# A change to a kernel

A Trainium2 kernel in raw Bass for eight cores. Each change is traced through the code before it is run; then its result is given, and at the end why.

## The inputs

From the reference program:

~~~python
kernel_name = 'mk_flamingo_gated_d2_seqx_r4_15be9a'
~~~

The reference program's inputs, by name, type and shape, before any split over the cores:

~~~text
x: float32 [8, 256, 512]
fside_S2_0: float32 [256]
ctx_2048: float32 [8, 256, 512]
g_xattn: float32 [2]
g_ffn: float32 [2]
L0_xattn_k: float32 [32, 512]
L0_ffn_router_w: float32 [512, 16]
L0_ffn_router_b: float32 [16]
L0_ffn_expert_w: float32 [512, 512]
L0_ffn_expert_b: float32 [512]
L1_xattn_Wq: float32 [512, 512]
L1_xattn_bq: float32 [512]
L1_xattn_Wkv: float32 [512, 1024]
L1_xattn_bkv: float32 [1024]
L1_xattn_Wp: float32 [512, 512]
L1_xattn_bp: float32 [512]
L1_ffn_weight: float32 [512, 512]
L1_ffn_bias: float32 [512]
~~~

## The kernel

This version passes the check below. Parts that the changes do not touch are left out, as marked.

~~~python
from contextlib import ExitStack
import numpy as np
import concourse.bass as bass
from concourse import mybir
ALU = mybir.AluOpType
ACT = mybir.ActivationFunctionType
AX = mybir.AxisListType
F32 = mybir.dt.float32
F32R = mybir.dt.float32r
BF16 = mybir.dt.bfloat16
FP16 = mybir.dt.float16
I32 = mybir.dt.int32
I16 = mybir.dt.int16
P = 128
BATCH, SEQ, D = 8, 256, 512
TOK = BATCH * SEQ
NT = TOK // P
CORES = BATCH
NQ = SEQ // P
NC = D // P
# ... lines 21 to 39 left out
def allocate(nc, ctx):
# ... lines 41 to 43 left out
    m.x = sb("x", [P, NT, D])
    def place(first, tiles=1):
        return m.x[:, first:first + tiles, :].rearrange("p t n -> p (t n)")
    m.earlier_tile = place(2).rearrange("p (o h k) -> p o h k", o=2, h=2)
    m.keys_bias, m.keys_ones = place(3).bitcast(BF16)[0:3, 0:D], place(3).bitcast(BF16)[0:3, D:D + P]
# ... lines 49 to 51 left out
    m.q_int = place(13, 2).bitcast(BF16)[:, 0:3 * D].rearrange("p (h s d) -> p h s d", h=HEADS, s=3)
# ... lines 53 to 56 left out
    m.ternary = sb("ternary", [P, NC, D], BF16)
# ... lines 58 to 63 left out
    m.bits = sb("bits", [P, STEPS + 1, 4], I32)
# ... lines 65 to 78 left out
    m.cand = sb("cand", [P, 2, 4], I32)
    m.reached = sb("reached", [P, 3])
    m.digit = sb("digit", [P, 1])
    m.shifted = sb("shifted", [P, 1], I32)
# ... lines 83 to 97 left out
    m.c_stage = c[:, 0:C_BUFFERS * D].rearrange("p (u n) -> p u n", u=C_BUFFERS)
    m.xn_stage = c[:, 4096:4096 + GROUP * D].rearrange("p (u n) -> p u n", u=GROUP)
    m.skip_stage = c[:, 6144:6144 + GROUP * D].rearrange("p (u n) -> p u n", u=GROUP)
    m.norm_stage = c[:, 4096:6144].rearrange("p (u n) -> p u n", u=4)
    m.xT_stage, m.mix_stage = (c[:, at:at + 1024].rearrange("p (u n) -> p u n", u=2) for at in (6144, 7168))
    m.values = c.rearrange("p (t n) -> p t n", t=NT)
# ... lines 104 to 107 left out
    m.expert_rows = [a[:, 2048 + r * D:2048 + (r + 1) * D] for r in range(NQ)]
    m.b_e, m.b_q = (a[BIAS_ROW:BIAS_ROW + 1, i * D:(i + 1) * D] for i in range(2))
    after_values, after_keys = ([d[:, 2 * D * i + half * D:2 * D * i + (half + 1) * D] for i in range(NC)] for half in (1, 0))
# ... lines 111 to 118 left out
def allocate_parts(nc, m, ctx):
    m.kv_high, m.kv_low = (ctx.enter_context(nc.sbuf_tensor(f"sb_kv_{name}", [P, 2, CB * GW * GW], F32R))
                           for name in ("high", "low"))
    m.toeplitz_high, m.toeplitz_low = (ctx.enter_context(nc.sbuf_tensor(f"sb_toeplitz_{name}", [P, 2, D], F32R))
                                       for name in ("high", "low"))
def allocate_later(nc, m, ctx):
    def sb(name, shape, dt=F32):
        return ctx.enter_context(nc.sbuf_tensor(f"sb_{name}", shape, dt))
    c = m.region_c[:]
    m.v_int = [sb("v_first", [P, D], BF16)[:], *(c.bitcast(BF16)[:, t * D:(t + 1) * D] for t in range(1, NT))]
    m.choice = sb("choice", [P, 4, 2, P])
    m.v_top = sb("v_top", [P, D])
    work = sb("work", [P, 4096])[:]
    m.k_work = work[:, 1024:2048].rearrange("p (u n) -> p u n", u=2)
    m.k_work = [m.k_work[:, 0, :], m.k_work[:, 1, :], m.w_e[:, 1, :], m.w_e[:, 2, :]]
    m.k_int = work[:, 0:512].bitcast(I16).rearrange("p (u n) -> p u n", u=2)
    m.k_parts = work[:, 2048:3584].bitcast(BF16).rearrange("p (u h s d) -> p u h s d", u=2, h=HEADS, s=3)
    m.s_drained = work.rearrange("p (u n) -> p u n", u=2)
    m.k_amax = work[:, 3840:3840 + 6 * HEADS].rearrange("p (u n) -> p u n", u=2)
    m.rank = work[:, 3584:3840].rearrange("p (a k) -> p a k", a=2)
    choice = m.choice[:]
    m.scores = choice[:, 0].rearrange("p a k -> p (a k)").rearrange("p (t e) -> p t e", t=NT)
    m.scoresT, m.chosen, m.equal = choice[:, 1], choice[:, 2], choice[:, 3]
    m.q_work = m.w_e[:, 0, :]
# ... lines 143 to 150 stand in the diff
    m.keysT = [t.bitcast(BF16).rearrange("p (t h k) -> p t h k", t=NT // 2, h=HEADS)[0:3 * HD] for t in (keys[:], m.region_a[:])]
def by_tile(t):
    return t.rearrange("p (c t k) -> p c t k", c=NC, t=NT)
def by_group(t):
    return t.rearrange("p (cb h i) -> p cb h i", cb=CB, h=NG)
def load_and_transpose(nc, m, io, sem):
    x_loaded = [sem(f"x_loaded{i}") for i in range(NT // GROUP)]
    c_loaded = [sem(f"c_loaded{i}") for i in range(C_BUFFERS)]
    ident_loaded = sem("ident_loaded")
    gates_loaded = sem("gates_loaded")
    small_loaded = sem("small_loaded")
    stats_done = sem("stats_done")
    ln_step = sem("ln_step")
    rstd_ready = sem("rstd_ready")
    consts_ready = sem("consts_ready")
    gates_ready = sem("gates_ready")
    ident_copied = sem("ident_copied")
    xn_ready = sem("xn_ready")
    xT_done = sem("xT_done")
    cT_done = sem("cT_done")
    xT_taken = sem("xT_taken")
    cT_taken = sem("cT_taken")
    skip_products = sem("skip_products")
    skip_sums = sem("skip_sums")
    skip_ready = sem("skip_ready")
    skip_added = sem("skip_added")
    x_dram = io["x"].rearrange("b (s p) d -> p (b s) d", p=P)
    c_dram = io["ctx_2048"].rearrange("b (s p) d -> (b s) p d", p=P)
    gating = [
        (m.gates[:, 0:2], io["g_xattn"].partition_broadcast(P)),
        (m.gates[:, 2:4], io["g_ffn"].partition_broadcast(P)),
        (m.skip_w[:], io["fside_S2_0"]),
        (m.same_group[:], io["same_group"]),
    ]
    smalls = [
        (m.same_expert[:], io["same_expert"]),
        (m.tile_of[:], io["tile_of"]),
        (m.bits[:], io["bits"].partition_broadcast(P)),
        (m.router_w[:], io["L0_ffn_router_w"].rearrange("(c p) n -> p c n", p=P)),
        (m.router_b[:], io["L0_ffn_router_b"].partition_broadcast(P)),
# ... lines 191 to 196 left out
    with nc.Block() as block:
        @block.sync
        def _(sp):
            def load_x(g):
                tiles = slice(GROUP * g, GROUP * (g + 1))
                sp.dma_start(m.x[:, tiles, :], x_dram[:, tiles, :]).then_inc(x_loaded[g], 16)
            def load_c(t):
                u = t % C_BUFFERS
                sp.dma_start(m.c_stage[:, u, :], c_dram[t]).then_inc(c_loaded[u], 16)
            sp.dma_start(m.ident[:], io["identity"]).then_inc(ident_loaded, 16)
            load_x(0)
            for dst, src in gating:
                sp.dma_start(dst, src).then_inc(gates_loaded, 16)
# ... lines 210 to 216 left out
            for dst, src in smalls:
                sp.dma_start(dst, src).then_inc(small_loaded, 16)
            for t in range(C_BUFFERS, NT):
                sp.wait_ge(cT_done, t - C_BUFFERS + 1)
                sp.wait_ge(skip_ready, t - C_BUFFERS + 1)
                load_c(t)
            for u in range(2):
                sp.dma_start(m.toeplitz[:, u, :], io["k_toeplitz"][u]).then_inc(m.toeplitz_loaded[u], 16)
        @block.vector
        def _(dve):
            def moments(g):
# ... lines 228 to 236 left out
                nc.vector.tensor_scalar(m.var_eps[:, tiles], m.mean_var[:, tiles, 1], LN_EPS, None, ALU.add).then_inc(ln_step, 1)
# ... lines 238 to 268 left out
        def _(pool):
# ... lines 270 to 276 left out
            def skip_add(t):
                pool.wait_ge(skip_ready, t + 1)
                nc.gpsimd.tensor_tensor(m.x[:, t, :], m.x[:, t, :], m.skip_stage[:, t % GROUP, :], ALU.add).then_inc(skip_added, 1)
# ... lines 280 to 326 left out
        def _(act):
# ... lines 328 to 330 left out
            nc.scalar.copy(m.ident16[:], m.ident[:]).then_inc(ident_copied, 1)
            nc.scalar.copy(m.identb[:], m.ident[:]).then_inc(ident_copied, 1)
# ... lines 333 to 341 left out
            def take(t, done, rowsT, bank, taken):
                act.wait_ge(done, t + 1)
                nc.scalar.copy(rowsT[:, :, t, :], ps[:, bank + t % TURNS, :].rearrange("p (c k) -> p c k", c=NC)).then_inc(taken, 1)
# ... lines 345 to 354 left out
def convolve(nc, m, io, sem):
# ... lines 356 to 381 left out
    with nc.Block() as block:
        @block.sync
        def _(sp):
            sp.dma_start(m.w_kv, io["L1_xattn_Wkv"].rearrange("(c p) n -> p c n", p=P)).then_inc(m.w_kv_loaded, 16)
            for g in range(2, NG):
                sp.wait_ge(toeplitz_low, g - 1)
                sp.dma_start(m.toeplitz[:, g % 2, :], io["k_toeplitz"][g]).then_inc(toeplitz_loaded[g % 2], 16)
        @block.scalar
        def _(act):
            for g in range(NG):
# ... lines 392 to 395 left out
                nc.scalar.copy(m.toeplitz_high[:, u, :], m.toeplitz[:, u, :]).then_inc(toeplitz_high, 1)
                for lo, hi in parts(g):
# ... lines 398 to 401 left out
                    nc.scalar.copy(m.kv_high[:, u, lo * WIDE:hi * WIDE], m.kv[:, u, lo * WIDE:hi * WIDE]).then_inc(kv_high, 1)
# ... lines 403 to 441 left out
        def _(dve):
# ... lines 443 to 456 left out
            def finish():
                g = NG - 1
                dve.wait_ge(mixed, g)
                for n in range(NC):
                    cbs, chunk = slice(CHUNK * n, CHUNK * (n + 1)), slice(WIDE * n, WIDE * (n + 1))
                    z = m.z[:, chunk].rearrange("p (cb j i) -> p cb j i", cb=CHUNK, i=GW)
                    y = m.psum[:, NC * (g % 2) + n, :].rearrange("p (cb j i) -> p cb j i", cb=CHUNK, i=GW)
                    dve.wait_ge(last_conv_done, n + 1)
                    nc.vector.tensor_tensor(z, y, c[:, cbs, g, :].unsqueeze(2).to_broadcast([P, CHUNK, GW, GW]), ALU.mult).then_inc(last_gated, 1)
                    dve.wait_ge(last_gated, n + 1)
                    nc.vector.tensor_reduce(out[:, cbs, g, :], z, AX.X, ALU.add).then_inc(mixed, 1)
            def gate(g):
                dve.wait_ge(conv_done, g + 1)
                if g:
                    dve.wait_ge(mixed, g)
                y = m.psum[:, NC * (g % 2):NC * (g % 2) + NC, :].rearrange("p c n -> p (c n)")
                nc.vector.tensor_tensor(four(m.z), four(y), c[:, :, g, :].unsqueeze(2).to_broadcast([P, CB, GW, GW]),
                                        ALU.mult).then_inc(gated, 1)
            def mix(g):
                dve.wait_ge(gated, g + 1)
                nc.vector.tensor_reduce(out[:, :, g, :], four(m.z), AX.X, ALU.add).then_inc(mixed, 1)
            start()
            split(1)
            for g in range(NG - 1):
                gate(g)
                if g + 2 < NG:
                    split(g + 2)
                mix(g)
# ... lines 485 to 490 stand in the diff
    tern_pe = sem("ternary_sum_done")
    query_loaded = m.query_loaded
    later_loaded = m.later_loaded
    staged = sem("mixed_staged")
    mixT_back = sem("mixT_back")
    mix_added = sem("mix_added")
    norm_stats = sem("norm_stats")
    rstd1_ready = sem("rstd1_ready")
    normed = sem("normed")
    normT_done = sem("normT_done")
    normT_taken = sem("normT_taken")
    logits_done = sem("logits_done")
    logits_taken = sem("logits_taken")
    route_step = sem("route_step")
    exp_done = sem("exp_done")
    scoresT_done = sem("scoresT_done")
    count_ready = sem("count_ready")
    total_done = sem("total_done")
    digit_step = sem("digit_step")
    cand_ready = sem("cand_ready")
    choose_step = sem("choose_step")
    choose_pe = sem("choose_pe")
    keys_done = sem("keys_done")
    values_done = sem("values_done")
# ... lines 515 to 517 left out
    values_taken = sem("values_taken")
# ... lines 519 to 523 left out
    magnitudes_ready = sem("magnitudes_ready")
# ... lines 525 to 527 left out
    v_step = sem("v_step")
# ... lines 529 to 533 left out
    v_rounded = m.v_rounded
    experts_done = sem("experts_done")
    ps = m.psum
    mixT, cT = by_tile(m.mixT), by_tile(m.cT)
    flat = m.scores.rearrange("p t e -> p (t e)")
    heads = [P, HEADS, HD]
    KEYS, VALUES = ps[:, 0:2, :], ps[:, 2:4, :]
    EXPERTS = ps[:, 4:4 + NQ, :]
    kTb, spare_kTb = (ps[0:3 * HD, at:at + 2, :].rearrange("p b n -> p (b n)").bitcast(BF16).rearrange("p (h k) -> p h k", h=HEADS)
                      for at in (4, 2))
    ROWS, LOGITS = ps[:, 6, :], ps[:, 7, 0:NT * NE].rearrange("p (t e) -> p t e", t=NT)
    TOTAL, COUNTS, EARLIER, WEIGHTS = (ps[:, 7, NT * NE + at:NT * NE + at + n] for at, n in ((0, 3), (3, 3), (6, 2), (8, NT)))
    SUM = KEYS[:, 0, 0:1]
    TURNED = [ps[:, bank, :] for bank in (6, 4, 5)]
    TURNS = len(TURNED)
    K_BUFFERS = len(m.k_work)
    amax, k_scale, k_inv = ([m.k_amax[:, u, i * HEADS:(i + 1) * HEADS] for u in range(2)] for i in range(3))
    VALUE_BEATS, BEATS = 2 * NT, 4 * NT
    PER = 2
    MIX, ROUTE = range(0, NT // PER), range(NT // PER, 2 * NT // PER)
    TERNARY = [ROUTE.start + i for i in (1, 3, 4, 5)]
    SOFTMAX = ROUTE.stop
    SCORES = SOFTMAX + 1
    SPACING = 2
# ... lines 558 to 565 stand in the diff
    ROUND = [VALUE_BEATS + 7 + 2 * (FIRST_BESIDE + max(SCALED_THERE.index(t) for t in (2 * g, 2 * g + 1) if t in SCALED_THERE)) for g in range(NT // 2)]
    LAST, SPARED = NT - 1, NT - 2
    END = BEATS + 10
    ORDER = [*range(NQ, NT), *range(NQ)]
    EARLY = 10
    def by_head(t):
        return t.rearrange("p (h d) -> p h d", h=HEADS)
    def over_head(t):
        return t.unsqueeze(2).to_broadcast(heads)
    def xT(i):
        return m.own_T[:, ORDER[i], :] if ORDER[i] < NQ else m.xT_stage[:, i % 2, :]
    def steps_at(b, half):
        step, rest = divmod(2 * (b - SCORES) + half, SPACING)
        return [step] if rest == 0 and 0 <= step < STEPS else []
    def keys_of(t):
        return m.keysT[t // (NT // 2)][:, t % (NT // 2), :, :]
    def key_turn(b):
        return (b - VALUE_BEATS) // 2
    def round_values(dve, g):
        dve.wait_ge(v_rows_ready, 1)
        tiles = (2 * g, 2 * g + 1)
        for t in tiles:
            if t in SCALED_HERE:
                nc.vector.tensor_tensor(m.values[:, t, :], m.values[:, t, :], m.v_top[:], ALU.mult).then_inc(scaled_here, 1)
        for t in tiles:
            if t in SCALED_HERE:
                dve.wait_ge(scaled_here, SCALED_HERE.index(t) + 1)
            else:
                dve.wait_ge(scaled_there, SCALED_THERE.index(t) + 1)
            if t:
                dve.wait_ge(v_rounded, t)
# ... lines 597 to 603 stand in the diff
        sp.wait_ge(staged, NT)
        sp.dma_start(m.w_e, io["L0_ffn_expert_w"].rearrange("(c p) n -> p c n", p=P)).then_inc(m.experts_loaded, 16)
        sp.dma_start(m.b_e, io["L0_ffn_expert_b"].unsqueeze(0)).then_inc(m.experts_loaded, 16)
        sp.dma_start(m.earlier_tile, io["earlier_tile"]).then_inc(chain_loaded, 16)
        sp.dma_start(m.b_p, io["L1_xattn_bp"].partition_broadcast(P)).then_inc(query_loaded, 16)
        sp.dma_start(m.b_f, io["L1_ffn_bias"].partition_broadcast(P)).then_inc(query_loaded, 16)
        sp.dma_start(m.w_q, io["L1_xattn_Wq"].rearrange("(c p) n -> p c n", p=P)).then_inc(query_loaded, 16)
        sp.dma_start(m.b_q, io["L1_xattn_bq"].unsqueeze(0)).then_inc(query_loaded, 16)
        sp.wait_ge(keys_done, NT)
        sp.dma_start(m.w_p, io["L1_xattn_Wp"].rearrange("(c p) n -> p c n", p=P)).then_inc(later_loaded, 16)
    def gpsimd(pool, tail):
# ... lines 615 to 620 stand in the diff
        def split_bias(given, rest, parts, loaded, step):
            pool.wait_ge(loaded, 16)
            nc.gpsimd.tensor_copy(parts[0], given).then_inc(step, 1)
            pool.wait_ge(step, 1)
            nc.gpsimd.tensor_tensor(rest, given, parts[0], ALU.subtract).then_inc(step, 1)
            pool.wait_ge(step, 2)
            nc.gpsimd.tensor_copy(parts[1], rest).then_inc(step, 1)
            pool.wait_ge(step, 3)
            nc.gpsimd.tensor_tensor(rest, rest, parts[1], ALU.subtract).then_inc(step, 1)
            pool.wait_ge(step, 4)
            nc.gpsimd.tensor_copy(parts[2], rest).then_inc(step, 1)
            pool.wait_ge(step, 5)
        def place_bias(rows, ones, parts, step):
            for n in (2, 1, 0):
                nc.gpsimd.tensor_copy(rows[0:n + 1], parts[n][0:n + 1]).then_inc(step, 1)
                pool.wait_ge(step, 8 - n)
            nc.gpsimd.memset(ones, 1.0).then_inc(step, 1)
        def split(t):
            k, parts = by_head(m.k_work[t % K_BUFFERS]), m.k_parts[:, t % 2]
            pool.wait_ge(k_high, 2 * t + 1)
            nc.gpsimd.tensor_tensor(k, k, parts[:, :, 0, :], ALU.subtract).then_inc(k_rest, 1)
            if 0 <= t - FIRST_BESIDE < len(SCALED_THERE):
# ... lines 643 to 648 stand in the diff
                deviations(slice(0, EARLY), 2 * EARLY + 2)
            if b == MIX.stop - 1:
                deviations(slice(EARLY, NT), 2 * NT + 2)
            if b == SOFTMAX:
                pool.wait_ge(normed, NT - NQ)
# ... lines 654 to 659 stand in the diff
        def project(n, half):
            t, u = n % NT, n % 2
            if n < NT:
                out, column, done, taken = VALUES, D, values_done, values_taken
            else:
                out, column, done, taken = KEYS, 0, keys_done, keys_scaled
            if half == 0 and t >= 2:
                pe.wait_ge(taken, t - 1)
            for c in (2 * half, 2 * half + 1):
# ... lines 669 to 679 stand in the diff
            if t == LAST:
                pe.wait_ge(last_step, 4)
            else:
                pe.wait_ge(k_rest, 2 * t + 2)
            if t == SPARED:
                pe.wait_ge(values_taken, NT)
                turned = spare_kTb
            else:
                turned = kTb
                if t:
                    pe.wait_ge(keysT_taken, t if t < SPARED else SPARED)
            for h in range(HEADS):
                last = nc.tensor.transpose(turned[:, h, :], m.k_parts[:, t % 2, h, :, :].rearrange("p s d -> p (s d)"), m.identb[:])
            last.then_inc(keysT_done, 1)
        def back(r):
            pe.wait_ge(staged, r + 1)
            if r >= TURNS:
                pe.wait_ge(mix_added, r - TURNS + 1)
            for c in range(NC):
                last = nc.tensor.transpose(TURNED[r % TURNS][:, c * P:(c + 1) * P], m.mix_stage[:, r % 2, c * P:(c + 1) * P], m.ident[:])
            last.then_inc(mixT_back, 1)
        def norm_rows(i):
            pe.wait_ge(normed, i + 1)
            if i >= TURNS:
# ... lines 704 to 718 left out
        def turn_scores():
            pe.wait_ge(route_step, 5)
            for half in range(2):
                last = nc.tensor.transpose(ROWS[:, half * P:(half + 1) * P], flat[:, half * P:(half + 1) * P], m.ident[:])
# ... lines 723 to 734 left out
        def turn_range():
            pe.wait_ge(v_step, NT + 1)
            for c in range(NC):
                last = nc.tensor.transpose(ROWS[:, c * P:(c + 1) * P], m.v_top[:, c * P:(c + 1) * P], m.ident[:])
            last.then_inc(v_pe, 1)
        def spread_scales():
            pe.wait_ge(v_amax_step, 3 + NC)
            nc.tensor.matmul(ROWS, m.ones[:], m.v_top[:], start=True, stop=True).then_inc(v_pe, 1)
        def counts():
# ... lines 744 to 746 left out
            for half in range(2):
                for other in range(2):
                    last = nc.tensor.matmul(EARLIER[:, half:half + 1], m.earlier_tile[:, other, half, :], m.count[:, 2 + other:3 + other],
                                            start=(other == 0), stop=(other == 1))
            last.then_inc(choose_pe, 1)
        def weights():
            pe.wait_ge(choose_step, 11)
            for half in range(2):
                last = nc.tensor.matmul(WEIGHTS[:, 8 * half:8 * half + 8], m.chosen[:, half, :], m.tile_of[:], start=True, stop=True)
            last.then_inc(choose_pe, 1)
        pe.wait_ge(m.w_kv_loaded, 16)
        for b in range(END):
# ... lines 759 to 768 left out
            if b == RANGE + 1:
                turn_range()
            if b == RANGE + 5:
# ... lines 772 to 787 left out
    def vector(dve, tail):
# ... lines 789 to 793 left out
        def add_mixed(r):
            dve.wait_ge(mixT_back, r + 1)
            nc.vector.scalar_tensor_tensor(m.x[:, r, :], TURNED[r % TURNS], m.gates[:, 0:1], m.x[:, r, :],
                                           ALU.mult, ALU.add).then_inc(mix_added, 1)
# ... lines 798 to 800 left out
        def aggregate(tiles, counted):
# ... lines 802 to 805 left out
            nc.vector.tensor_scalar(m.var_eps[:, tiles.start:tiles.stop], m.mean_var[:, tiles.start:tiles.stop, 1],
                                    LN_EPS, None, ALU.add).then_inc(norm_stats, 1)
# ... lines 808 to 814 left out
        def softmax():
# ... lines 816 to 818 left out
            nc.vector.tensor_tensor(m.scores, LOGITS, m.router_b[:].unsqueeze(1).to_broadcast(shape), ALU.add).then_inc(logits_taken, 1)
# ... lines 820 to 824 left out
            nc.vector.tensor_reduce(whole, m.scores, AX.X, ALU.add).then_inc(route_step, 1)
# ... lines 826 to 833 left out
        def count(step):
            dve.wait_ge(cand_ready, step + 1)
            for j, reaching in enumerate((m.chosen, m.equal, m.rank)):
                nc.vector.tensor_scalar(reaching.rearrange("p a k -> p (a k)"), st, cands[:, step % 2, j:j + 1], None, ALU.is_ge, ALU.add,
                                        accum_out=m.count[:, 8 + j:9 + j]).then_inc(count_ready, 1)
        def decide(step):
            cand = m.cand[:, step % 2, 3:4].to_broadcast([P, 4])
            dve.wait_ge(total_done, step + 1)
            nc.vector.tensor_scalar(m.reached[:], TOTAL, CAP - 0.5, None, ALU.is_ge, ALU.add, accum_out=m.digit[:]).then_inc(digit_step, 1)
# ... lines 843 to 847 left out
        def search(b, half):
            for step in steps_at(b, half):
# ... lines 850 to 852 left out
        def choose():
            dve.wait_ge(cand_ready, STEPS + 1)
            nc.vector.tensor_scalar(eq, st, tau, None, ALU.is_equal).then_inc(choose_step, 1)
            nc.vector.tensor_scalar(ch, st, tau, None, ALU.is_gt, ALU.add, accum_out=m.count[:, 1:2]).then_inc(choose_step, 1)
            dve.wait_ge(choose_step, 2)
            nc.vector.tensor_reduce(m.count[:, 2:4], m.equal, AX.X, ALU.add).then_inc(choose_step, 1)
            for half in range(2):
                nc.vector.tensor_tensor_scan(m.rank[:, half, :], m.ones[:], m.equal[:, half, :], 0.0, ALU.mult, ALU.add).then_inc(choose_step, 1)
        def admit():
            room = m.count[:, 4:5]
            dve.wait_ge(choose_pe, 1)
            nc.vector.tensor_scalar(room, COUNTS[:, 0:1], -1.0, float(CAP), ALU.mult, ALU.add).then_inc(choose_step, 1)
# ... lines 865 to 867 left out
            for half, limit in enumerate((m.count[:, 5:6], m.count[:, 6:7])):
                nc.vector.scalar_tensor_tensor(m.rank[:, half, :], m.rank[:, half, :], limit, m.equal[:, half, :],
                                               ALU.is_le, ALU.mult).then_inc(choose_step, 1)
            dve.wait_ge(choose_step, 9)
            nc.vector.tensor_tensor(m.chosen, m.chosen, m.rank, ALU.add).then_inc(choose_step, 1)
# ... lines 873 to 878 left out
        def ternary(part):
            total, guarded, inverse = (m.tmp16[:, 2 * NT + i:2 * NT + i + 1] for i in range(3))
            if part == 0:
                dve.wait_ge(weight_loaded, 16)
                nc.vector.tensor_reduce(total, m.raw, AX.XY, ALU.add, apply_absolute_value=True).then_inc(tern, 1)
            if part == 1:
                dve.wait_ge(tern_pe, 1)
                nc.vector.tensor_scalar(m.ternary_scale[:], SUM, 1.0 / (D * D), None, ALU.mult).then_inc(tern, 1)
                dve.wait_ge(tern, 2)
                nc.vector.tensor_scalar(guarded, m.ternary_scale[:], 1e-10, None, ALU.add).then_inc(tern, 1)
# ... lines 889 to 891 left out
                nc.vector.tensor_scalar(m.quant, m.raw, inverse, MAGIC, ALU.mult, ALU.add).then_inc(tern, 1)
# ... lines 893 to 899 left out
            dve.wait_ge(keys_done, t + 1)
            nc.vector.tensor_reduce(amax[t % 2], by_head(KEYS[:, t % 2, :]), AX.X, ALU.max, apply_absolute_value=True).then_inc(k_scale_step, 1)
            dve.wait_ge(k_scale_step, 3 * t + 1)
            if t >= 2:
                dve.wait_ge(k_rescaled, t - 1)
            nc.vector.tensor_scalar(k_scale[t % 2], amax[t % 2], 1.0 / QMAX, GUARD, ALU.mult, ALU.max).then_inc(k_scale_step, 1)
            dve.wait_ge(k_scale_step, 3 * t + 2)
            nc.vector.reciprocal(k_inv[t % 2], k_scale[t % 2]).then_inc(k_scale_step, 1)
        def round_keys(t):
            k_int = by_head(m.k_int[:, t % 2, :])
            dve.wait_ge(k_scale_step, 3 * t + 3)
            nc.vector.tensor_tensor(k_int, by_head(KEYS[:, t % 2, :]), over_head(k_inv[t % 2]), ALU.mult).then_inc(keys_scaled, 1)
            if t >= K_BUFFERS:
                dve.wait_ge(k_rest, 2 * (t - K_BUFFERS) + 2)
            dve.wait_ge(keys_scaled, t + 1)
            nc.vector.tensor_tensor(by_head(m.k_work[t % K_BUFFERS]), k_int, over_head(k_scale[t % 2]), ALU.mult).then_inc(k_rescaled, 1)
        def split_last():
            k, parts = by_head(m.k_work[LAST % K_BUFFERS]), m.k_parts[:, LAST % 2]
            dve.wait_ge(k_rescaled, NT)
            dve.wait_ge(keysT_done, LAST - 1)
            nc.vector.tensor_copy(parts[:, :, 0, :], k).then_inc(last_step, 1)
            dve.wait_ge(last_step, 1)
            nc.vector.tensor_tensor(k, k, parts[:, :, 0, :], ALU.subtract).then_inc(last_step, 1)
            dve.wait_ge(last_step, 2)
# ... lines 924 to 936 stand in the diff
            nc.vector.tensor_reduce(v_amax, ROWS.rearrange("p (c k) -> p c k", c=NC), AX.X, ALU.max).then_inc(v_amax_step, 1)
            dve.wait_ge(v_amax_step, 1)
            nc.vector.tensor_scalar(v_scale, v_amax, 1.0 / QMAX, GUARD, ALU.mult, ALU.max).then_inc(v_amax_step, 1)
            dve.wait_ge(v_amax_step, 2)
            nc.vector.reciprocal(v_inv, v_scale).then_inc(v_amax_step, 1)
            dve.wait_ge(v_amax_step, 3)
            for c in range(NC):
# ... lines 944 to 950 stand in the diff
                    normalise(i)
            if b in MIX:
                for r in range(PER * b, PER * (b + 1)):
                    add_mixed(r)
                    if r:
                        moments(r - 1)
                if b == MIX.stop - 3:
                    aggregate(range(0, EARLY), 1)
                if b == MIX.stop - 1:
                    moments(NT - 1)
                    aggregate(range(EARLY, NT), EARLY + 1)
            if b in ROUTE:
                for i in range(PER * (b - ROUTE.start), PER * (b - ROUTE.start + 1)):
                    if i + 3 < NT:
                        normalise(i + 3)
            if b in TERNARY:
                ternary(TERNARY.index(b))
            if b == SOFTMAX:
                softmax()
            if b == SCORES:
                take_scores()
                count(0)
            search(b, 0)
            if b == CHOOSE:
                choose()
            if b == COUNT + 1:
                admit()
            if b == WEIGH:
# ... lines 979 to 988 stand in the diff
            if b % 2 == 0 and 0 <= key_turn(b) - 1 < NT:
                scale_keys(key_turn(b) - 1)
            if b % 2 and 0 <= key_turn(b) - 1 < NT:
                round_keys(key_turn(b) - 1)
            if b == BEATS + 1:
                split_last()
            if b == BEATS + 3:
                dve.wait_ge(keysT_done, SPARED + 1)
                nc.vector.tensor_copy(keys_of(SPARED), spare_kTb).then_inc(spared_taken, 1)
            if b == BEATS + 5:
                dve.wait_ge(keysT_done, NT)
                nc.vector.tensor_copy(keys_of(LAST)[:, HEADS // 2:, :], kTb[:, HEADS // 2:, :]).then_inc(spared_taken, 1)
            if b in ROUND:
                round_values(dve, ROUND.index(b))
    def scalar(act, tail):
        def stage_mixed(r):
# ... lines 1005 to 1014 stand in the diff
            nc.scalar.copy(xT(i), TURNED[(NT + i) % TURNS]).then_inc(normT_taken, 1)
        def high(t):
            act.wait_ge(k_rescaled, t + 1)
            if t >= 2:
                act.wait_ge(keysT_done, t - 1)
            nc.scalar.copy(m.k_parts[:, t % 2, :, 0, :], by_head(m.k_work[t % K_BUFFERS])).then_inc(k_high, 1)
        def middle(t):
            act.wait_ge(k_rest, 2 * t + 1)
            nc.scalar.copy(m.k_parts[:, t % 2, :, 1, :], by_head(m.k_work[t % K_BUFFERS])).then_inc(k_high, 1)
        def take_keys(t):
            act.wait_ge(keysT_done, t + 1)
            taken = HEADS // 2 if t == LAST else HEADS
            nc.scalar.copy(keys_of(t)[:, 0:taken, :], kTb[:, 0:taken, :]).then_inc(keysT_taken, 1)
        stage_mixed(0)
        stage_mixed(1)
        for b in range(END):
            if b in MIX:
                for r in range(PER * b + 2, min(PER * (b + 1) + 2, NT)):
                    stage_mixed(r)
            if b in ROUTE:
                for i in range(PER * (b - ROUTE.start), PER * (b - ROUTE.start + 1)):
                    take_normed(i)
            if b == SOFTMAX:
                act.wait_ge(route_step, 2)
                nc.scalar.activation(flat, flat, ACT.Exp).then_inc(exp_done, 1)
            if b == SCORES + 1:
# ... lines 1041 to 1048 stand in the diff
            for step in tail.get(b, ()):
                step()
            if b % 2 == 0 and 0 <= key_turn(b) - 2 < LAST:
                high(key_turn(b) - 2)
                middle(key_turn(b) - 2)
            if b % 2 and 0 <= key_turn(b) - 3 < NT and key_turn(b) - 3 != SPARED:
                take_keys(key_turn(b) - 3)
    programs.sync, programs.gpsimd, programs.tensor, programs.vector, programs.scalar = sync, gpsimd, tensor, vector, scalar
    programs.round_values, programs.ROUNDED = round_values, len(ROUND)
    programs.keys_scaled = keys_scaled
    programs.spared_taken, programs.tern = spared_taken, tern
    programs.WEIGH, programs.BEATS, programs.keysT_taken = WEIGH, BEATS, keysT_taken
    return programs
def attend(nc, m, io, sem, before):
    v_rounded = m.v_rounded
    prepared = sem("weights_prepared")
    consts_set = sem("constants_set")
    scores_done = sem("scores_done")
    drained = sem("drained")
    bias_ready = sem("bias_ready")
    weighed = sem("weighed")
    turned = sem("turned")
    pT_first = sem("pT_first")
    pT_second = sem("pT_second")
# ... lines 1073 to 1112 left out
    END_STATS, END_MOMENTS, END_VARIANCE, END_RSTD = (m.ln_query[:, at:at + n] for at, n in ((0, 6), (6, 2), (8, 1), (9, 1)))
    LN_LAST = [m.ln_last[:, i:i + 1] for i in range(5)]
    out_dram = io["out"].rearrange("(s p) d -> s p d", p=P)
    LN255 = float(np.log(AMAX))
    half = 2 * D
    WEIGH, BEATS = before.WEIGH, before.BEATS
# ... lines 1119 to 1121 left out
    def at(tile, number):
# ... lines 1123 to 1143 left out
    with nc.Block() as block:
        @block.sync
        def _(sp):
            before.sync(sp)
            for e in range(NQ):
                sp.wait_ge(out_ready, e + 1)
                sp.dma_start(out_dram[e], m.x[:, e, :]).then_inc(stored, 16)
            sp.wait_ge(stored, 16 * NQ)
        @block.tensor
        def _(pe):
            def scores(it, h, u):
# ... lines 1155 to 1161 left out
                for j in range(2):
                    last = nc.tensor.matmul(S[u][:, j * D:(j + 1) * D], m.qT[head // (HEADS // 2)][:, head % (HEADS // 2), :],
                                            m.keysT[u][:, NC * j:NC * (j + 1), head, :], start=True, stop=True)
                last.then_inc(scores_done, 1)
            def turn(it, h):
                n = HEADS * it + h
                pe.wait_ge(weighed, n + 1)
                for i, emptied in enumerate((pT_first, pT_second)):
                    wait(pe, emptied, n)
                    for j in range(NT // 2):
                        last = nc.tensor.transpose(T[i][:, j * P:(j + 1) * P],
                                                   m.n_int[:, h % 2, i * half + j * P:i * half + (j + 1) * P].bitcast(FP16),
                                                   m.ident16[:])
                    last.then_inc(turned, 1)
            def values(it, h):
# ... lines 1177 to 1223 left out
            def begin_projection(e):
                pe.wait_ge(o_copied, e + 1)
                if at(e, 0):
# ... lines 1227 to 1255 left out
            def slots(it):
                steps = stages(it, queries, projection, last)
                first, final = at(it, 0), at(it, NQ - 1)
                for s in range(HEADS):
# ... lines 1260 to 1268 left out
                    if not first or s >= 3:
                        values(it, s - 3)
# ... lines 1271 to 1273 left out
            def epilogue():
                turn(NQ, -2)
                values(NQ, -3)
                turn(NQ, -1)
                values(NQ, -2)
                values(NQ, -1)
# ... lines 1280 to 1285 left out
        def _(dve):
            def drain(it, h):
# ... lines 1288 to 1291 left out
                for u in range(2):
                    dve.wait_ge(scores_done, 2 * n + u + 1)
                    nc.vector.tensor_scalar(m.s_drained[:, h % 2, u * half:(u + 1) * half], S[u], m.q_scale[:, h:h + 1], None,
                                            ALU.mult, ALU.min, accum_out=m.least[:, 2 * (h % 2) + u:2 * (h % 2) + u + 1]).then_inc(drained, 1)
            def empty_second(it, h):
# ... lines 1297 to 1299 left out
                nc.vector.tensor_copy(m.pT[:, h % 2, half:2 * half], T[1].bitcast(I16)).then_inc(pT_second, 1)
            def shift(it, h):
# ... lines 1302 to 1304 left out
                nc.vector.tensor_scalar(m.bias[:, u:u + 1], m.least[:, 2 * u:2 * u + 1], m.least[:, 2 * u + 1:2 * u + 2], LN255,
                                        ALU.min, ALU.add).then_inc(bias_ready, 1)
            def add_experts(r):
                dve.wait_ge(m.experts_taken, r + 1)
                row = m.x[:, r, :]
                nc.vector.scalar_tensor_tensor(row, m.expert_rows[r], m.token_w[:, r, :], row, ALU.mult, ALU.add).then_inc(x2_ready, 1)
# ... lines 1311 to 1315 left out
                nc.vector.tensor_scalar(m.var_eps[:, r:r + 1], m.mean_var[:, r, 1:2], LN_EPS, None, ALU.add).then_inc(b_moments, 1)
            def norm_query_in(q):
# ... lines 1318 to 1324 left out
                nc.vector.tensor_tensor(row, row, m.b_p, ALU.add).then_inc(x2_kept, 1)
# ... lines 1326 to 1352 left out
            def add_projection(e):
# ... lines 1354 to 1356 left out
                nc.vector.scalar_tensor_tensor(m.x3, MISC, m.gates[:, 1:2], m.x[:, e, :], ALU.mult, ALU.add,
                                               accum_out=LN_LAST[0]).then_inc(x3_ready, 1)
            def finish(f):
                dve.wait_ge(f_done, f + 1)
                dve.wait_ge(x3_kept, 2 * f + 2)
                nc.vector.scalar_tensor_tensor(m.x[:, f, :], MISC, m.f_scale, m.x[:, f, :], ALU.mult, ALU.add).then_inc(out_ready, 1)
# ... lines 1363 to 1365 left out
            def norm_last_tile():
# ... lines 1367 to 1372 left out
                nc.vector.tensor_scalar(END_VARIANCE, END_MOMENTS[:, 1:2], LN_EPS, None, ALU.add).then_inc(end_step, 1)
                nc.vector.tensor_tensor(m.x[:, f, :], m.x3, m.b_f, ALU.add).then_inc(x3_kept, 2)
# ... lines 1375 to 1383 left out
            def round_first():
# ... lines 1385 to 1388 left out
                nc.vector.tensor_scalar(m.q_work, m.q_work, MAGIC, None, ALU.add).then_inc(q_rounded, 1)
# ... lines 1390 to 1397 left out
            def slots(it):
                steps = stages(it, queries, projection, last)
                first = at(it, 0)
# ... lines 1401 to 1419 left out
        def _(pool):
# ... lines 1421 to 1425 left out
            def deviation(ln, squares, moments, tile):
# ... lines 1427 to 1429 left out
                nc.gpsimd.tensor_tensor(ln[3], ln[3], constant(2), ALU.add).then_inc(moments, 1)
                pool.wait_ge(moments, 4 * tile + 3)
                nc.gpsimd.tensor_tensor(ln[4], ln[3], m.minus_half[:, 0:1], ALU.pow).then_inc(moments, 1)
            def normalise(ln, dst, src, moments, normed, tile):
                pool.wait_ge(moments, 4 * tile + 4)
                nc.gpsimd.tensor_tensor(dst, src, ln[1].to_broadcast([P, D]), ALU.add).then_inc(normed, 1)
                pool.wait_ge(normed, 2 * tile + 1)
                nc.gpsimd.tensor_tensor(dst, dst, ln[4].to_broadcast([P, D]), ALU.mult).then_inc(normed, 1)
            def keep(src, bias, tile, kept):
                nc.gpsimd.tensor_tensor(src, src, bias, ALU.add).then_inc(kept, 1)
# ... lines 1440 to 1448 left out
            def round_queries(q):
# ... lines 1450 to 1453 left out
                nc.gpsimd.tensor_tensor(m.q_work, m.q_work, constant(3).to_broadcast([P, D]), ALU.add).then_inc(q_rounded, 1)
# ... lines 1455 to 1461 left out
            def constants():
                for column, value in enumerate((-1.0 / D, 1.0 / D, LN_EPS, MAGIC)):
# ... lines 1464 to 1485 left out
        def _(act):
# ... lines 1487 to 1498 left out
            def empty_first(it, h):
# ... lines 1500 to 1502 left out
                nc.scalar.copy(m.pT[:, h % 2, 0:half], T[0].bitcast(I16)).then_inc(pT_first, 1)
            def copy_query_in(q):
                act.wait_ge(b_turned, q + 1)
                nc.scalar.copy(m.xT, MISC).then_inc(b_copied, 1)
            def copy_queries(q):
                act.wait_ge(q_scale_step, 3 * q + 1)
                wait(act, q_rounded, 3 * q)
                nc.scalar.copy(m.q_work, MISC).then_inc(q_taken, 1)
            def copy_queries_low(q):
                act.wait_ge(q0_turned, q + 1)
                wait(act, drained, 2 * HEADS * q - HEADS)
                nc.scalar.copy(m.qT[0], Q_MISC).then_inc(qT0_ready, 1)
            def copy_queries_high(it):
                act.wait_ge(q1_turned, it + 1)
                wait(act, drained, 2 * HEADS * it)
                nc.scalar.copy(m.qT[1], Q_MISC).then_inc(qT1_ready, 1)
            def copy_attention(e):
                act.wait_ge(o_turned, e + 1)
                wait(act, f_done, e)
                nc.scalar.copy(m.oT, MISC).then_inc(o_copied, 1)
            def copy_last_in(f):
                act.wait_ge(c_turned, f + 1)
                act.wait_ge(p_done, f + 1)
                nc.scalar.copy(m.oT, MISC).then_inc(c_copied, 1)
# ... lines 1527 to 1538 left out
            def slots(it):
                steps = stages(it, queries, projection, last)
                first = at(it, 0)
# ... lines 1542 to 1558 left out
def build(nc, io):
    with ExitStack() as ctx:
        def sem(name):
            return ctx.enter_context(nc.semaphore(name))
        m = allocate(nc, ctx)
        with ExitStack() as first:
            m.same_group = first.enter_context(nc.sbuf_tensor("sb_same_group", [P, P], F32))
            m.toeplitz = first.enter_context(nc.sbuf_tensor("sb_toeplitz", [P, 2, D], F32))
            load_and_transpose(nc, m, io, sem)
            allocate_parts(nc, m, first)
            convolve(nc, m, io, sem)
        allocate_later(nc, m, ctx)
        attend(nc, m, io, sem, mix_route_and_project(nc, m, io, sem))
# ... lines 1572 to 1577 left out
    tiles = np.array([b * NQ + s for b in batch_order(core) for s in range(NQ)]).reshape(2, NT // 2)
# ... lines 1579 to 1589 left out
_WEIGHTS = ["fside_S2_0", "g_xattn", "g_ffn", "L0_ffn_router_w", "L0_ffn_router_b", "L0_ffn_expert_w",
            "L0_ffn_expert_b", "L1_xattn_Wq", "L1_xattn_bq", "L1_xattn_Wkv", "L1_xattn_bkv", "L1_xattn_Wp", "L1_xattn_bp",
            "L1_ffn_weight", "L1_ffn_bias"]
def kernel(**inputs):
# ... lines 1594 to 1600 left out
    windows = np.lib.stride_tricks.sliding_window_view(padded, D, axis=1)
# ... lines 1602 to 1609 left out
    io = {name: nc.dram_tensor(name, a.shape, mybir.dt.from_np(a.dtype), kind="ExternalInput").ap()
          for name, a in per_core[0].items()}
    io["out"] = nc.dram_tensor("out", (SEQ, D), F32, kind="ExternalOutput").ap()
    build(nc, io)
    result = run_bass_kernel_spmd(nc, per_core, core_ids=list(range(CORES)))
    return np.stack([r["out"] for r in result.results])
~~~

## The check

Each version is built for the chip and then run in the instruction-level simulator with its race detector on. The run must end, and the outputs must be finite and agree with the reference within bounds. A version can fail by a data race, a semaphore race, a deadlock, NaN or inf, wrong values, a read of memory that it has not written, or a refusal by the build. The simulator fills memory that was never written with NaN and refuses most reads of bytes that still belong to an earlier tile.

## Change 1, to the kernel above

~~~diff
--- before.py
+++ after.py
@@ -143,8 +143,10 @@
     flat = choice.rearrange("p n a k -> p (n a k)")
     m.o, m.oT = flat[:, 0:D], flat[:, D:2 * D]
     keys = sb("keys", [P, 8192])
-    m.values_bias = keys[:, 0:D]
-    m.magnitudes = keys[:, D:3 * D].rearrange("p (u n) -> p u n", u=2)
+    m.v_bias_given, m.v_bias_rest = keys[0:3, 0:512], keys[0:3, 512:1024]
+    m.magnitudes = work[:, 512:1536].rearrange("p (u n) -> p u n", u=2)
+    m.v_bias_parts = [keys[0:3, at:at + 256].bitcast(BF16) for at in (7424, 7680, 7936)]
+    m.values_bias, m.values_ones = (keys[0:3, at:at + n].bitcast(BF16) for at, n in ((1024, 256), (1280, 64)))
     m.k_bias_given, m.k_bias_rest = keys[0:3, 1536:2048], keys[0:3, 6144:6656]
     m.k_bias_parts = [keys[0:3, at:at + 256].bitcast(BF16) for at in (6656, 6912, 7168)]
     m.raw, m.quant = (keys[:, at:at + NC * D].rearrange("p (c n) -> p c n", c=NC) for at in (2048, 4096))
@@ -485,6 +487,7 @@
             finish()
 def mix_route_and_project(nc, m, io, sem):
     values_bias_loaded = sem("values_bias_loaded")
+    v_bias_step = sem("values_bias_step")
     weight_loaded = sem("last_weight_loaded")
     chain_loaded = sem("chain_loaded")
     tern = sem("ternary_step")
@@ -558,8 +561,7 @@
     CHOOSE = SCORES + (STEPS * SPACING + 1) // 2
     COUNT = CHOOSE + 2
     WEIGH = COUNT + 4
-    REACH = range(3, VALUE_BEATS + 3, 2)
-    RANGE = REACH[-1]
+    RANGE = VALUE_BEATS + 1
     SCALED_HERE = [1, 3, 5]
     SCALED_THERE = [t for t in range(NT) if t not in SCALED_HERE]
     FIRST_BESIDE = NT - 2 - len(SCALED_THERE)
@@ -597,7 +599,7 @@
             nc.vector.tensor_scalar(m.v_int[t], m.values[:, t, :], MAGIC, MAGIC, ALU.add, ALU.subtract).then_inc(v_rounded, 1)
     programs = Core()
     def sync(sp):
-        sp.dma_start(m.values_bias, io["L1_xattn_bkv"][D:2 * D].partition_broadcast(P)).then_inc(values_bias_loaded, 16)
+        sp.dma_start(m.v_bias_given, io["L1_xattn_bkv"][D:2 * D].partition_broadcast(3)).then_inc(values_bias_loaded, 16)
         sp.dma_start(m.k_bias_given, io["L1_xattn_bkv"][0:D].partition_broadcast(3)).then_inc(k_bias_loaded, 16)
         sp.dma_start(m.raw, io["L1_ffn_weight"].rearrange("(c p) n -> p c n", p=P)).then_inc(weight_loaded, 16)
         sp.wait_ge(normed, NT - NQ)
@@ -615,6 +617,11 @@
         def deviations(tiles, ready):
             pool.wait_ge(norm_stats, ready)
             nc.gpsimd.tensor_tensor(m.rstd[:, tiles, 0], m.var_eps[:, tiles], m.minus_half[:, tiles], ALU.pow).then_inc(rstd1_ready, 1)
+        def reach(t):
+            pool.wait_ge(magnitudes_ready, t + 1)
+            pool.wait_ge(v_step, t + 1)
+            nc.gpsimd.tensor_tensor(m.v_top[:].bitcast(I32), m.magnitudes[:, t % 2, :].bitcast(I32), m.v_top[:].bitcast(I32),
+                                    ALU.max).then_inc(v_step, 1)
         def scale_values(t):
             pool.wait_ge(v_rows_ready, 1)
             nc.gpsimd.tensor_tensor(m.values[:, t, :], m.values[:, t, :], m.v_top[:], ALU.mult).then_inc(scaled_there, 1)
@@ -643,6 +650,8 @@
                 scale_values(SCALED_THERE[t - FIRST_BESIDE])
             pool.wait_ge(k_high, 2 * t + 2)
             nc.gpsimd.tensor_tensor(parts[:, :, 2, :], k, parts[:, :, 1, :], ALU.subtract).then_inc(k_rest, 1)
+        split_bias(m.v_bias_given, m.v_bias_rest, m.v_bias_parts, values_bias_loaded, v_bias_step)
+        place_bias(m.values_bias, m.values_ones, m.v_bias_parts, v_bias_step)
         split_bias(m.k_bias_given, m.k_bias_rest, m.k_bias_parts, k_bias_loaded, k_bias_step)
         for b in range(END):
             if b == MIX.stop - 2:
@@ -654,6 +663,8 @@
                 place_bias(m.keys_bias, m.keys_ones, m.k_bias_parts, k_bias_step)
             for step in tail.get(b, ()):
                 step()
+            if b % 2 == 0 and 2 <= b <= VALUE_BEATS:
+                reach(b // 2 - 1)
             if b % 2 == 0 and 0 <= key_turn(b) - 2 < LAST:
                 split(key_turn(b) - 2)
     def tensor(pe, tail):
@@ -669,11 +680,15 @@
                 for step in steps_at(2 * n + half, c % 2):
                     total(step)
                 last = nc.tensor.matmul(out[:, u, :], cT[:, c, t, :], m.w_kv[:, c, column:column + D],
-                                        start=(c == 0), stop=(c == NC - 1 and n < NT))
+                                        start=(c == 0), stop=False)
             if half and n >= NT:
                 if t == 0:
                     pe.wait_ge(k_bias_step, 9)
                 last = nc.tensor.matmul(out[:, u, :], m.keys_ones, m.keys_bias, start=False, stop=True)
+            if half and n < NT:
+                if t == 0:
+                    pe.wait_ge(v_bias_step, 9)
+                last = nc.tensor.matmul(out[:, u, :], m.values_ones, m.values_bias, start=False, stop=True)
             if half:
                 last.then_inc(done, 1)
         def turn_keys(t):
@@ -924,13 +939,6 @@
             nc.vector.tensor_copy(parts[:, :, 1, :], k).then_inc(last_step, 1)
             dve.wait_ge(last_step, 3)
             nc.vector.tensor_tensor(parts[:, :, 2, :], k, parts[:, :, 1, :], ALU.subtract).then_inc(last_step, 1)
-        def take_values(t):
-            dve.wait_ge(values_done, t + 1)
-            nc.vector.tensor_tensor(m.values[:, t, :], VALUES[:, t % 2, :], m.values_bias, ALU.add).then_inc(values_taken, 1)
-        def reach(t):
-            dve.wait_ge(magnitudes_ready, t + 1)
-            dve.wait_ge(v_step, t + 1)
-            nc.vector.tensor_tensor(m.v_top[:], m.magnitudes[:, t % 2, :], m.v_top[:], ALU.max).then_inc(v_step, 1)
         def value_scales():
             v_scale, v_amax, v_inv = (m.v_scale[:, i * NC:(i + 1) * NC] for i in range(3))
             dve.wait_ge(v_pe, 1)
@@ -944,7 +952,6 @@
                 nc.vector.tensor_scalar(m.v_top[:, c * P:(c + 1) * P], m.ident[:], v_inv[:, c:c + 1], None, ALU.mult).then_inc(v_amax_step, 1)
         nc.vector.memset(m.v_top[:], 0.0).then_inc(v_step, 1)
         nc.vector.tensor_copy(m.cand[:, 0, :], m.bits[:, 0, :]).then_inc(cand_ready, 1)
-        dve.wait_ge(values_bias_loaded, 16)
         for b in range(END):
             if b == MIX.stop - 1:
                 for i in range(3):
@@ -979,10 +986,6 @@
                 weigh_tokens()
             for step in tail.get(b, ()):
                 step()
-            if b % 2 == 0 and 2 <= b <= VALUE_BEATS:
-                take_values(b // 2 - 1)
-            if b in REACH:
-                reach(REACH.index(b))
             if b == RANGE + 3:
                 value_scales()
             search(b, 1)
@@ -1005,10 +1008,12 @@
             if r >= 2:
                 act.wait_ge(mixT_back, r - 1)
             nc.scalar.copy(m.mix_stage[:, r % 2, :].rearrange("p (c k) -> p c k", c=NC), mixT[:, :, r, :]).then_inc(staged, 1)
-        def take_magnitudes(t):
-            act.wait_ge(values_taken, t + 1)
+        def take_values(t):
+            act.wait_ge(values_done, t + 1)
+            nc.scalar.copy(m.values[:, t, :], VALUES[:, t % 2, :]).then_inc(values_taken, 1)
             if t >= 2:
                 act.wait_ge(v_step, t)
+            act.wait_ge(values_taken, t + 1)
             nc.scalar.activation(m.magnitudes[:, t % 2, :], m.values[:, t, :], ACT.Abs).then_inc(magnitudes_ready, 1)
         def take_normed(i):
             act.wait_ge(normT_done, i + 1)
@@ -1041,8 +1046,8 @@
                 for r in range(NQ):
                     act.wait_ge(experts_done, r + 1)
                     nc.scalar.copy(m.expert_rows[r], EXPERTS[:, r, :]).then_inc(m.experts_taken, 1)
-            if b + 1 in REACH:
-                take_magnitudes(REACH.index(b + 1))
+            if b % 2 == 0 and 2 <= b <= VALUE_BEATS:
+                take_values(b // 2 - 1)
             if b == RANGE + 6:
                 act.wait_ge(v_pe, 2)
                 nc.scalar.copy(m.v_top[:], ROWS).then_inc(v_rows_ready, 1)
~~~

### Trace

1. Hunks in order.
- `allocate_later`: bias rows in `keys`, three partitions; `magnitudes` moves from `keys` to `work[:, 512:1536]`; new `v_bias_parts`, `values_bias`, `values_ones`.
- New semaphore `v_bias_step`.
- `REACH` goes; `RANGE = VALUE_BEATS + 1`.
- `sync`: bias load becomes `partition_broadcast(3)`.
- `gpsimd`: new `reach(t)`, int32 max on `v_top`, `v_step`; bias split and placed at the start; `reach` called on even beats 2..32.
- `tensor`: value groups end with a bias matmul, waiting for `v_bias_step` 9.
- `vector`: `take_values`, `reach` and the bias wait go.
- `scalar`: `take_values` copies PSUM banks 2 and 3 to `m.values`, then takes Abs.

2. Do the `keys` slices collide? In fp32 columns: given 0:512, rest 512:1024, rows 1024:1280, ones 1280:1344, key bias 1536:2048, raw 2048:4096, quant 4096:6144, key rest 6144:6656, key parts 6656:7424, value parts 7424:7680, 7680:7936, 7936:8192. All are disjoint. `m.keysT` overlays `keys`, but its first write follows `keysT_done`, which PE posts after the last value matmul; Pool finished with the bias inputs before that matmul could start. Disjoint in space and in time.

3. Does the bias count reach 9? `split_bias` increments five times. `place_bias` takes n=2, 1, 0 and waits for 6, 7, 8; the memset gives 9. Rows end as high, middle and low: n=2 writes rows 0..2, n=1 overwrites 0..1, n=0 overwrites row 0. All three source rows exist, because the DMA broadcasts to three partitions. Ones hold 64 fp32 columns, which is 128 bf16. The product is [128,3] by [3,512] and fills one bank. The `pe.wait_ge(v_bias_step, 9)` closes the reads.

4. Is the accumulation group sound? For n<16 the chain has `start=(c == 0)`, `stop=False`, then the bias with `start=False, stop=True`. The search totals interleaved by `total(step)` go to bank 7, not banks 2 and 3, so they do not clear these bits. The PSUM page of the Trainium skill says that a matmul without the first flag adds where the bits are set; here they are. The three bf16 parts carry the fp32 bias.

5. PSUM reuse: `project` waits for `values_taken` ≥ t-1 for t≥2. For t=2 this is 1, so the copy of tile 0 is over before bank 2 is written. For t=15 it is 14, so tile 13 has left bank 3. The spare key transpose waits for `values_taken` 16. ScalarE may read fp32 PSUM. No collision follows.

6. Does ACT write `m.values` over live staging? Tiles 8..11 cover `norm_stage`; tile 8 is written in beat 18, after ACT itself waited for every `normT_done` in beats 8..15. Tiles 12, 13 cover `xT_stage` and 14, 15 `mix_stage`; their PE readers precede `values_done` 13 and later on PE. Abs has its own `act.wait_ge(values_taken, t + 1)` after the copy, so the same-engine read is held.

7. `v_step`: the DVE memset gives 1, and `reach(t)` waits for t+1 before raising it to t+2. There is always one pending incrementer. Abs(t) waits for `v_step` ≥ t, meaning `reach(t-2)` is complete and its buffer free. `turn_range` waits for 17, all sixteen. For t=0, 1 no wait is needed. Pool's own successive reads of `v_top` are held by the `v_step` wait as well.

8. Is int32 max right? Magnitudes are nonnegative, so bit order equals value order. The Trainium skill's GPSIMD page gives exactness for the 32-bit integer add and says that the ordinary elementwise path computes in fp32. If max goes through fp32, a pattern near 2^30 is rounded to a multiple of 64, a relative change near 4e-6 in the range. That moves an int8 scale negligibly and 127 still rounds to 127. All operands are in SBUF, so Pool may reach them.

9. Deadlock? PE beats 0, 1 yield `values_done` 1; ACT beat 2 copies; Pool beat 2 reaches. Middle: PE beat 16 begins tile 8 and needs `values_taken` 7, from ACT beat 14. Pool beats 6 and 7 run `deviations` before that beat's `reach`, and `reach(2)` needs only earlier ACT and PE beats. Last: PE beat 34 needs `reach(15)` of Pool beat 32. Each of these waits goes to the same or an earlier beat, without a cycle in the printed lines.

10. Now `magnitudes` in `work`. Buffer 0 is 512:1024, which is free: `k_int` is 0:512. Buffer 1 is 1024:1536, exactly `k_work[0]`. Does `round_keys(0)`, on DVE in beat 35, write it before `reach(15)` on Pool has read it? Its direct waits are `k_scale_step` 3 and `keys_scaled` 1, resting on `keys_done` 1. PE posts that in beat 33, knowing only `values_taken` 14. These waits do not order the pair, and the DVE `reach` that once did so is gone.

11. Is there another path? `turn_range` on PE in beat 34 waits for `v_step` 17, hence `reach(15)` and Abs(15). `value_scales` is at DVE beat 36, too late. `admit` waits for `choose_pe` 1, posted by PE `counts()`. `SCORES` is 17. `STEPS` is left out. Softmax scores are at most 1.0, below bit 30, and three candidates per step settle two bits, so 15 steps fits. Then `CHOOSE` is 32, `COUNT` 34, and `admit` runs in DVE beat 35, ahead of `round_keys(0)` in that beat's body. If PE issues `counts()` in beat 34 after `turn_range`, the chain Pool to PE to DVE is complete. The call of `counts()` is in left-out lines; its definition follows those of `turn_range` and `spread_scales`. With 16 steps `admit` would fall in beat 36 and the overlap would be open.

12. Other removed waits: DVE no longer waits for `values_done` or `values_bias_loaded`; the latter is now Pool's. DVE's later reads of `m.values` follow `v_rows_ready`, which ACT posts after all its copies. `v_top` is rewritten by DVE only after `v_pe`.

13. Weighing: bias, PSUM, semaphore counts and numerics close. The riskiest access is the `k_work[0]` write over `magnitudes[1]`; `admit`'s `dve.wait_ge(choose_pe, 1)` behind `turn_range` appears to close it, subject to the unseen `STEPS` and call order. The forecast is a pass, with a data race as the main alternative.

Verdict before the run: it passes the check (chance of passing: 60 in 100).

### Result

The version was refused by the build.

~~~text
AssertionError: tensor_tensor on nc.gpsimd: max on dt.int32 tiles is rejected by neuron-cc (NCC_EBIR039 "Integer operation max with dtype int32 not supported on Pool engine"): the neuron-cc build used here keeps 32-bit integer compares, max and min on the Vector engine by policy (the compiler back end's canOpExecuteOnPool), not for want of a Pool datapath; use nc.vector.tensor_tensor, and revisit this check if neuron-cc changes that policy
  line 1145, in run: prologue()
  line 1474, in prologue: before.gpsimd(pool, {0: [constants], WEIGH + 1: [lambda: query_deviation(0)], WEIGH + 3: [lambda: query_deviation(1)]})
  line 667, in gpsimd: reach(b // 2 - 1)
  line 623, in reach: nc.gpsimd.tensor_tensor(m.v_top[:].bitcast(I32), m.magnitudes[:, t % 2, :].bitcast(I32), m.v_top[:].bitcast(I32),
~~~

## Trying a fix

The message refuses `nc.gpsimd.tensor_tensor` with `max` on `dt.int32` tiles. Its line 623 is the call in `reach`, its line 667 the first caller, on an even beat from 2 on. The old `reach` took the same maximum in fp32 on `nc.vector`; the change moved it to Pool and also added `.bitcast(I32)` to all three operands. Step 8 weighed the rounding of such a maximum and missed that the compiler keeps 32-bit integer max off Pool. Both tensors are allocated fp32, with Abs results on one side and a start of 0.0 on the other, so a repair needs only an fp32 maximum on Pool. Moving `reach` back to DVE would also satisfy the build, but would undo the change's purpose. The other Pool instructions that the change adds are subtracts, copies and a memset, so none repeats the slip.

~~~diff
--- before.py
+++ after.py
@@ -621,6 +621,5 @@
             pool.wait_ge(magnitudes_ready, t + 1)
             pool.wait_ge(v_step, t + 1)
-            nc.gpsimd.tensor_tensor(m.v_top[:].bitcast(I32), m.magnitudes[:, t % 2, :].bitcast(I32), m.v_top[:].bitcast(I32),
-                                    ALU.max).then_inc(v_step, 1)
+            nc.gpsimd.tensor_tensor(m.v_top[:], m.magnitudes[:, t % 2, :], m.v_top[:], ALU.max).then_inc(v_step, 1)
         def scale_values(t):
             pool.wait_ge(v_rows_ready, 1)
~~~

The refusal names integer max only, and the patched operands are fp32 in SBUF, so the build should accept them. The result is the exact maximum of nonnegative values; waits and counts stay as they were. The remaining risk is the overlap of `magnitudes` buffer 1 with `k_work[0]`, which the build refusal may have hidden: its order likely rests on `counts()` following `turn_range` and on `STEPS`. A pass is more likely than a data race. Chance of passing: 77 in 100.

The patched version was refused by the build.

~~~text
AssertionError: tensor_tensor on nc.gpsimd: max with in0 dt.float32, in1 dt.float32 and out dt.float32 has no Pool-engine datapath: with a floating-point out the Pool engine runs only pow, or add, subtract and mult on floating-point inputs (neuron-cc: NCC_IBIR766 "the Pool engine only supports pow/add/subtract/mult for float TensorTensor", or NCC_IXCG966 / NCC_IXCG083 when in0 is a 32- or 64-bit integer); use nc.vector.tensor_tensor
  line 1144, in run: prologue()
  line 1473, in prologue: before.gpsimd(pool, {0: [constants], WEIGH + 1: [lambda: query_deviation(0)], WEIGH + 3: [lambda: query_deviation(1)]})
  line 666, in gpsimd: reach(b // 2 - 1)
  line 623, in reach: nc.gpsimd.tensor_tensor(m.v_top[:], m.magnitudes[:, t % 2, :], m.v_top[:], ALU.max).then_inc(v_step, 1)
~~~

### A second try, on top of the first

The first cause fell short: dropping the bitcast removed the int32 refusal, but line 623, reached through line 666, now fails because Pool's `tensor_tensor` runs, for a floating-point out, only pow, or add, subtract and mult on floating-point inputs. Both forms of `max` are thus refused on Pool, and the placement of `reach` is itself the fault. The maximum has to run on DVE. The bias matmul and the ScalarE evacuation, the rest of the change, can stay. `reach(t)` fits odd DVE beat 2t+3, after ACT's `take_values(t)` in beat 2t+2; beat 33 then precedes `turn_range` in PE beat 34. The overlap of step 10 needs care too: `round_keys(0)` writes `k_work[0]`, the new `magnitudes` buffer 1. DVE should therefore wait there for `v_step` 17, the completion of `reach(15)`, instead of resting on left-out lines.

~~~diff
--- before.py
+++ after.py
@@ -618,8 +618,4 @@
             pool.wait_ge(norm_stats, ready)
             nc.gpsimd.tensor_tensor(m.rstd[:, tiles, 0], m.var_eps[:, tiles], m.minus_half[:, tiles], ALU.pow).then_inc(rstd1_ready, 1)
-        def reach(t):
-            pool.wait_ge(magnitudes_ready, t + 1)
-            pool.wait_ge(v_step, t + 1)
-            nc.gpsimd.tensor_tensor(m.v_top[:], m.magnitudes[:, t % 2, :], m.v_top[:], ALU.max).then_inc(v_step, 1)
         def scale_values(t):
             pool.wait_ge(v_rows_ready, 1)
@@ -663,6 +659,4 @@
             for step in tail.get(b, ()):
                 step()
-            if b % 2 == 0 and 2 <= b <= VALUE_BEATS:
-                reach(b // 2 - 1)
             if b % 2 == 0 and 0 <= key_turn(b) - 2 < LAST:
                 split(key_turn(b) - 2)
@@ -922,4 +916,6 @@
         def round_keys(t):
             k_int = by_head(m.k_int[:, t % 2, :])
+            if t == 0:
+                dve.wait_ge(v_step, NT + 1)
             dve.wait_ge(k_scale_step, 3 * t + 3)
             nc.vector.tensor_tensor(k_int, by_head(KEYS[:, t % 2, :]), over_head(k_inv[t % 2]), ALU.mult).then_inc(keys_scaled, 1)
@@ -939,4 +935,8 @@
             dve.wait_ge(last_step, 3)
             nc.vector.tensor_tensor(parts[:, :, 2, :], k, parts[:, :, 1, :], ALU.subtract).then_inc(last_step, 1)
+        def reach(t):
+            dve.wait_ge(magnitudes_ready, t + 1)
+            dve.wait_ge(v_step, t + 1)
+            nc.vector.tensor_tensor(m.v_top[:], m.magnitudes[:, t % 2, :], m.v_top[:], ALU.max).then_inc(v_step, 1)
         def value_scales():
             v_scale, v_amax, v_inv = (m.v_scale[:, i * NC:(i + 1) * NC] for i in range(3))
@@ -986,4 +986,6 @@
             for step in tail.get(b, ()):
                 step()
+            if b % 2 and 3 <= b <= RANGE:
+                reach((b - 3) // 2)
             if b == RANGE + 3:
                 value_scales()
~~~

DVE ran this fp32 maximum before the change, so the build should accept it. Beats 3 to 33 give sixteen calls, and with the memset `v_step` reaches 17. Each call waits on an earlier ACT beat, which adds no cycle in the printed lines. The wait in `round_keys(0)` closes the overlap with `magnitudes` and counts increments already issued. What remains is a fault that the refusals hid, in the bias rows or a left-out line. Chance of passing: 84 in 100.

The patched version passed the check.

The pass confirms that DVE accepts the fp32 maximum and that the bias matmul and ScalarE evacuation can stay; the patched version was not run on a chip. The patch cures the fault and gives up the move of `reach` to Pool. The first try's remark that moving `reach` back to DVE would undo the change's purpose was too strong, for only that one of the moves is taken back. No run tested the wait in `round_keys(0)` alone, so neither its need nor the guess of the first forecast about `counts()` and `STEPS` is proven.

## Why change 1 failed

The deciding rule comes from the two build messages: Pool's `tensor_tensor` is accepted or refused by operator and dtype together, and `max` is refused there both for int32 tiles, by compiler policy, and for fp32 tiles, for want of a datapath. Before the change `reach` issued this maximum in fp32 on `nc.vector`, so neither limit applied. The overlap of `magnitudes` with `k_work[0]` never showed as a fault in any run.

On a chip. The build refuses this version, so no program exists and nothing reaches a chip.

The trace in hindsight. Step 8 went wrong. It asked "Is int32 max right?", settled the values, and closed legality with "All operands are in SBUF, so Pool may reach them." Access to the memory was taken for support of the operator at that dtype. The GPSIMD page's exactness belongs to the 32-bit integer add and gives no permission for `max`. The printed warning was the pair of `.bitcast(I32)` and `ALU.max` on `nc.gpsimd`, beside a removed Vector line that did the same maximum in fp32.

Step 10 was sound in asking about `magnitudes[1]` over `k_work[0]`, but step 11 closed it on a guessed `STEPS` and an unseen call of `counts()`. No run settled that overlap for a `reach` on Pool. In the patched version `magnitudes` stays in `work`, while `reach(15)` in beat 33 and `round_keys(0)` in beat 35 are both issued on the Vector queue, with a wait for `v_step` 17 between them.

A small slip in step 9 had no bearing on the result: `reach(2)` does not need "only earlier ACT and PE beats", because in Pool beat 6 it waits for `magnitudes_ready` 3, which ACT posts in its own beat 6. Nor does Pool beat 7 have a `reach` for `deviations` to precede, since `reach` is called on even beats only.

To carry over. When an elementwise operation moves to Pool, check the operator together with its dtype against what the builder accepts there. Permission for a 32-bit integer add, or operands lying in SBUF, does not cover a max, whether int32 or fp32.
